# A change to a kernel

A Trainium2 kernel in raw Bass. Each change is traced through the code before it is run; then its result is given, and at the end why.

## The inputs

From the reference program:

~~~python
kernel_name = 'mk_adaln_attn_ffn_d1_seqx_r8_685fd6'
~~~

The reference program's inputs, by name, type and shape:

~~~text
x: float32 [128, 32, 256]
cond_2048: float32 [128, 256]
L0_cond_W_ih: float32 [256, 768]
L0_cond_W_hh: float32 [256, 768]
L0_cond_b_ih: float32 [768]
L0_cond_b_hh: float32 [768]
L0_attn_Wq: float32 [256, 256]
L0_attn_bq: float32 [256]
L0_attn_Wk: float32 [256, 256]
L0_attn_bk: float32 [256]
L0_attn_Wv: float32 [256, 256]
L0_attn_bv: float32 [256]
L0_attn_Wo: float32 [256, 256]
L0_attn_bo: float32 [256]
L0_cond2_coupling: float32 [256, 256]
L0_cond2_bias: float32 [256]
L0_ffn_w_gate: float32 [832, 256]
L0_ffn_w_up: float32 [832, 256]
L0_ffn_w_down: float32 [256, 832]
~~~

## The kernel

This version passes the check below. Parts that the changes do not touch are left out, as marked.

~~~python
import math
from contextlib import ExitStack
import concourse.bass as bass
from concourse import mybir
F32 = mybir.dt.float32
BF16 = mybir.dt.bfloat16
FP16 = mybir.dt.float16
F32R = mybir.dt.float32r
ALU = mybir.AluOpType
ACT = mybir.ActivationFunctionType
X = mybir.AxisListType.X
T = 32
B = 128
NI = 832
NK = 7
DT = 0.01
EPSILON = 0.08
ALPHA = 0.7
BETA = 0.8
CLAMP = 20.0
HALF = 1536.0
MAGIC = 12582912.0 + 0x6600
TINY = 1e-5
def bulk_units():
    first = [("gi", 0, m) for m in range(6)]
    at_step = []
    for t in range(T):
        n, i = divmod(t, 2)
        here = [("gi", n + 1, 3 * i + m) for m in range(3)] if n < 15 else []
        here += [("qk", n - 1, 2 * i + m) for m in range(2)] if n > 0 else []
        at_step.append(here)
    last = [("qk", 15, i) for i in range(4)]
    number = {u: i for i, u in enumerate(first + sum(at_step, []) + last)}
    return first, at_step, last, number
def build(nc, xT, condT, wih, whh, bih, bhh, wq, wk, wv, wo, bqkvo, coupT, cbias, wgT, wuT, wdT, out):
    c = DT / 2
    K1 = EPSILON * c
    A = K1 * BETA
    SH = ALPHA / BETA
    n2 = 1 - A + A * A
    n3 = 1 - 2 * A * n2
    U = 3 / K1
# ... lines 43 to 50 left out
    with ExitStack() as ctx:
        def sb(name, shape, dt=F32):
            return ctx.enter_context(nc.sbuf_tensor(name, shape, dt))
        def sem(name):
            return ctx.enter_context(nc.semaphore(name))
        PS = ctx.enter_context(nc.psum_tensor("PS", [128, 8, 512], F32))
        x_s = sb("x_s", [128, 2, T * B])
# ... lines 58 to 60 left out
        cond = sb("cond", [128, 2, B])
# ... lines 62 to 67 left out
        ba = sb("ba", [128, 4, 2])
        cb = sb("cb", [128, 2])
# ... lines 70 to 72 left out
        wsum = sb("wsum", [128, 4])
        wmean = sb("wmean", [128, 4])
        wscale = sb("wscale", [128, 4])
        big = sb("big", [128, 8256])
        kp = lambda d: d.rearrange("(k p) n -> p k n", p=128)
        halves = lambda a: a.rearrange("p (k n) -> p k n", k=2)
        two = lambda a: a.rearrange("p (m n) -> p m n", m=2)
        raw = lambda a: a.bitcast(F32R)
        flat = lambda a: a.rearrange("p k n -> p (k n)")
# ... lines 82 to 91 left out
        w_src = [stages[0][:, 0:2 * NI], stages[1][:, 0:2 * NI], stages[2]]
        w_dst = [flat(wg_q), flat(wu_q), flat(wd_q)]
# ... lines 94 to 102 left out
        PR, PN, PZ = PS[:, 0, 0:256], PS[:, 1, 0:256], PS[:, 2, 0:256]
        cut = lambda at, n: halves(part[:, at:at + n])
        v_hi, v_lo = ([cut(at, 1024), cut(at + 2048, 1024)] for at in (0, 1024))
        wv_hi, wv_lo, wo_hi, wo_lo = cut(5120, 512), cut(5632, 512), cut(8192, 512), cut(8704, 512)
        f_hi, f_lo = ([a] * 7 + [b] for a, b in ((cut(6144, 1024), v_hi[0]), (cut(7168, 1024), v_lo[0])))
        Vs = [big[:, 1024 * r:1024 * (r + 1)].rearrange("p (g n) -> p g n", g=4) for r in range(2)]
        PT = [big[:, 2048 + 2048 * r:4096 + 2048 * r].rearrange("p (u n) -> p u n", u=16) for r in range(2)]
        Sc, Sm, Ee, Pn = (big[:, 6144 + 512 * i:6656 + 512 * i].rearrange("p (u n) -> p u n", u=16)
                          for i in range(4))
        mx, sm, ri = (big[:, 8192 + 16 * i:8208 + 16 * i] for i in range(3))
        banks = PS[:, 0:4, :].rearrange("p g n -> p (g n)").rearrange("p (u n) -> p u n", u=16)
        feats = PS[:, 5:7, :].rearrange("p g n -> p (g n)").rearrange("p (g k n) -> p g k n", g=4, k=2)
        bc = lambda v: v.rearrange("p (u o) -> p u o", o=1).broadcast_to([128, 16, 32])
        quads = [slice(32 * j, 32 * j + 32) for j in range(4)]
        unit = lambda g, hd: (hd % 2) * 8 + g * 2 + hd // 2
        out_bank = lambda i, m: {(6, 1): 0, (7, 0): 1, (7, 1): 3}.get((i, m), 7)
        pos = [0]
        h_all = flat(h_s[:, :, :])
        areas = [h_all[:, 2240:4096], h_all[:, 5888:8192], flat(q_s[:, :, :]), big[:, :]]
        def take(n):
            if pos[0] + n > areas[0].shape[1]:
                areas.pop(0)
                pos[0] = 0
            at = pos[0]
            pos[0] += n
            return areas[0][:, at:at + n]
        coupU = halves(take(512))
        id_q1, id_s2, id_z3 = (take(128) for _ in range(3))
        qn = [take(256) for _ in range(2)]
        pn = [take(256) for _ in range(2)]
# ... lines 133 to 140 left out
        hf = take(NK * 128)
        sm_ = take(64)
        wvec = take(8)
        mag = take(2)
        qiT = halves(take(128).bitcast(BF16))
        hqT = take(NK * 64).bitcast(BF16).rearrange("p (k n) -> p k n", k=NK)
        bfh = lambda bank, a, n: PS[:, bank, a:a + n // 2].bitcast(FP16)
# ... lines 148 to 151 left out
        drive = k_s[:, 0, 1792:3840].rearrange("p (r k n) -> p r k n", r=2, k=2)
        I_at = lambda t: drive[:, t // 4 % 2, :, t % 4 * B:(t % 4 + 1) * B]
        x1n = [k_s[:, 1, 1792 + 256 * r:2048 + 256 * r] for r in range(2)]
        by416 = lambda a: a.rearrange("p (s n) -> p s n", s=2)
        q_at = lambda i, a, n=1: sm_[:, 8 * (i % 4) + a:8 * (i % 4) + a + n]
        h_at = lambda i, a, n=1: sm_[:, 32 + 8 * (i % 4) + a:32 + 8 * (i % 4) + a + n]
        wide = lambda a, n: a.broadcast_to([128, n])
# ... lines 159 to 162 left out
        ld_b, ld_whh, ld_cond, ld_ba, ld_wqk, ld_wv, ld_cb = (
            sem(n) for n in ("ld_b", "ld_whh", "ld_cond", "ld_ba", "ld_wqk", "ld_wv", "ld_cb"))
# ... lines 165 to 174 left out
        s_wv, s_vs0, s_wo, s_zero, s_vhi, s_split = (
            sem(n) for n in ("s_wv", "s_vs0", "s_wo", "s_zero", "s_vhi", "s_split"))
        s_S, s_Vp, s_pv, s_o = sem("s_S"), sem("s_Vp"), sem("s_pv"), sem("s_o")
        s_V, s_sc, s_e, s_fhi = sem("s_V"), sem("s_sc"), sem("s_e"), sem("s_fhi")
        s_mx, s_sm, s_sum, s_ri, s_P, s_PT, s_F, s_add = (
            sem(n) for n in ("s_mx", "s_sm", "s_sum", "s_ri", "s_P", "s_PT", "s_F", "s_add"))
        s_wz, s_abs, s_wsum, s_wmean, s_wrec, s_wup, s_wlow, s_wq, s_wd = (
            sem(n) for n in ("s_wz", "s_abs", "s_wsum", "s_wmean", "s_wrec", "s_wup", "s_wlow", "s_wq", "s_wd"))
        s_q0, s_cb, s_mag, s_cp = sem("s_q0"), sem("s_cb"), sem("s_mag"), sem("s_cp")
        s_x1t, s_x1k, s_dr = sem("s_x1t"), sem("s_x1k"), sem("s_dr")
        s_th, s_sq, s_w, s_ps, s_next, s_seed = (sem(n) for n in ("s_th", "s_sq", "s_w", "s_ps", "s_next", "s_seed"))
# ... lines 186 to 190 left out
        s_red, s_tq, s_s1, s_hN, s_mxh, s_thh, s_s2, s_osc, s_out, s_wvec = (
            sem(n) for n in ("s_red", "s_tq", "s_s1", "s_hN", "s_mxh", "s_thh", "s_s2", "s_osc", "s_out", "s_wvec"))
# ... lines 193 to 196 left out
        def slot_free(e, u):
            if number[u] >= 5:
                kind, a, b = numbered[number[u] - 5]
                if kind == "gi":
                    e.wait_ge(s_gi, 6 * a + b + 1)
                else:
                    e.wait_ge(s_qk, 4 * a + b + 1)
# ... lines 204 to 242 left out
        def tensor(pe):
# ... lines 244 to 310 left out
            def scores(i):
                if i:
                    pe.wait_ge(s_sc, i)
                else:
                    pe.wait_ge(s_qk, 62)
                    pe.wait_ge(s_qka, 2)
                for g in range(4):
                    for hd in range(4):
                        a, kk, at, u = 64 * (hd % 2), hd // 2, (4 * i + g) * 128, unit(g, hd)
                        r = pe.matmul(PS[:, u // 4, u % 4 * 128:(u % 4 + 1) * 128], q_s[a:a + 64, kk, at:at + 128],
                                      k_s[a:a + 64, kk, at:at + 128], start=True, stop=True)
                r.then_inc(s_S, 1)
            def values(i, hf):
# ... lines 324 to 329 left out
                if (i, hf) != (0, 0):
                    pe.wait_ge(s_V, 2 * i + hf)
                for g in (2 * hf, 2 * hf + 1):
                    passes = [(x[:, k, g * 128:(g + 1) * 128], w[:, k, :]) for k in range(2)
# ... lines 334 to 337 left out
                r.then_inc(s_Vp, 1)
            def feats_of(i):
                pe.wait_ge(s_V, 2 * i + 2)
                if i:
                    pe.wait_ge(s_F, i)
                pe.wait_ge(s_PT, i + 1)
                for g in range(4):
                    for hd in range(4):
                        a, off = 64 * (hd % 2), ((g % 2) * 2 + hd // 2) * 128
                        r = pe.matmul(PS[a:a + 64, 5 + g // 2, off:off + 128], Vs[i % 2][:, g, hd * 64:(hd + 1) * 64],
                                      PT[i % 2][:, unit(g, hd), :], start=True, stop=True)
                r.then_inc(s_pv, 1)
            def weight_sum(w):
                pe.wait_ge(s_abs, w + 1)
                pe.matmul(PS[:, 7, w:w + 1], ones[:, :], wsum[:, w:w + 1], start=True, stop=True).then_inc(s_wsum, 1)
            def project(i, m):
                bank, ms = out_bank(i, m), slice(m * 128, (m + 1) * 128)
                if (i, m) == (0, 0):
                    pe.wait_ge(s_wo, 2)
                elif m == 0 and i in (3, 4, 5):
                    pe.wait_ge(s_wmean, i - 2)
                elif bank == 7:
                    pe.wait_ge(s_add, 2 * i + m)
                else:
                    pe.wait_ge(s_sc, 8)
                pe.wait_ge(s_F, i + 1)
                passes = [(w[:, k, ms], x[:, k, :]) for k in range(2)
                          for w, x in ((wo_lo, f_hi[i]), (wo_hi, f_lo[i]), (wo_hi, f_hi[i]))]
                for n, (w, x) in enumerate(passes):
                    r = pe.matmul(PS[:, bank, :], raw(w), raw(x), start=n == 0, stop=n == 5)
                r.then_inc(s_o, 1)
            for i in range(10):
                if i < 8:
# ... lines 371 to 374 left out
                if i >= 2:
                    if i in (5, 6, 7):
                        pe.wait_ge(s_add, 2 * (i - 2))
                        weight_sum(i - 5)
                    project(i - 2, 0)
# ... lines 380 to 385 left out
            def add(m, w, x):
                return pe.matmul(PS[:, m, 0:128], w, x, start=False, stop=True, skip_group_check=True)
            def coupled(slot, scale=None, x=None):
                pe.wait_ge(s_seed, 2 * slot + 1)
                pe.wait_ge(s_th, 2 * slot + 1)
                add(0, coupU[:, 0, 0:128], cm(th, 0))
                pe.wait_ge(s_seed, 2 * slot + 2)
                add(1, coupU[:, 0, 128:256], cm(th, 0))
                pe.wait_ge(s_th, 2 * slot + 2)
                for m in range(2):
                    r = add(m, coupU[:, 1, m * 128:(m + 1) * 128], cm(th, 1))
                    if x is not None:
                        r = add(m, scale, cm(x, m))
                    r.then_inc(s_ps, 1)
            pe.wait_ge(s_cp, 4)
            for t in range(T + 4):
# ... lines 402 to 427 left out
                if 0 <= t - 3 < T:
                    i = t - 3
                    if i:
                        pe.wait_ge(s_osc, i)
                        pe.wait_ge(s_x1k, i)
                    else:
                        pe.wait_ge(s_wd, 2)
                    pe.wait_ge(s_hqT, i + 1)
                    for k in range(NK):
                        r = pe.matmul(po, hqT[0:pk[k], k, :], wd_q[0:pk[k], k, :], start=k == 0, stop=k == NK - 1)
# ... lines 438 to 475 left out
        def scalar(ac):
            def gi_out(u):
                kind, n, m = u
                if n == 0 and m == 0:
                    ac.wait_ge(s_bg, 2)
                ac.wait_ge(s_bulk, number[u] + 1)
                ac.activation(gi[:, n % 2, m, :], bulk_bank(u), ACT.Identity, bias=bg[:, m:m + 1]).then_inc(s_gi, 1)
# ... lines 483 to 510 left out
            def keep_values(i, hf):
                if i >= 2 and hf == 0:
                    ac.wait_ge(s_pv, i - 1)
                ac.wait_ge(s_Vp, 2 * i + hf + 1)
                ac.activation(Vs[i % 2][:, 2 * hf:2 * hf + 2, :].rearrange("p g n -> p (g n)"), PS[:, 4, :],
                              ACT.Copy).then_inc(s_V, 1)
            def keep_scores(i):
                if i:
                    ac.wait_ge(s_sm, i)
                ac.wait_ge(s_S, i + 1)
                for r in quads:
                    o = ac.activation(Sc[r], banks[r, :, r], ACT.Copy, scale=0.5)
                o.then_inc(s_sc, 1)
            def keep_feats(i):
                four = lambda a, kk: a[:, kk, :].rearrange("p (g n) -> p g n", g=4)
                if 0 < i < 7:
                    ac.wait_ge(s_o, 2 * i)
                ac.wait_ge(s_pv, i + 1)
                for kk in range(2):
                    o = ac.activation(raw(four(f_hi[i], kk)), feats[:, :, kk, :], ACT.Identity,
                                      bias=ba[:, 2, kk:kk + 1])
                o.then_inc(s_fhi, 1)
            def weight_abs(w):
                ac.wait_ge(ld_wd if w == 2 else ld_w[w], 32 if w == 2 else 16)
                if w == 1:
                    ac.wait_ge(s_Vp, 8)
                if w == 2:
                    ac.wait_ge(s_wz, 1)
                    ac.wait_ge(s_Vp, 10)
                ac.activation(w_dst[w], w_src[w], ACT.Abs, accum_out=wsum[:, w:w + 1]).then_inc(s_abs, 1)
            for i in range(9):
                if i == 8:
                    keep_feats(7)
                if i < 8:
                    keep_scores(i)
                    keep_values(i, 0)
                    if i:
                        ac.wait_ge(s_P, i)
                    ac.wait_ge(s_sm, i + 1)
                    ac.activation(Ee, Sm, ACT.Exp).then_inc(s_e, 1)
# ... lines 551 to 553 left out
                    if i == 0:
                        ac.wait_ge(ld_wo, 16)
                        ac.activation(raw(wo_hi), wo_s, ACT.Copy).then_inc(s_wo, 1)
                if 1 <= i < 8:
                    keep_feats(i - 1)
            def drive_block(n, k):
                ac.activation(drive[:, n % 2, k, :], x_s[:, k, n * 512:(n + 1) * 512], ACT.Identity,
                              bias=cb[:, k:k + 1], scale=U).then_inc(s_dr, 1)
            def stage(slot):
                s = slot % 4
                src = qn[slot // 4 % 2] if s == 0 else qs[s - 1]
                for m in range(2):
                    if slot == 0:
                        ac.wait_ge(s_q0, 1)
                    elif s == 0:
                        ac.wait_ge(s_q, slot // 2 - 1 + m)
                    else:
                        ac.wait_ge(s_next, 2 * slot - 1 + m)
                    ac.activation(cm(th, m), cm(src, m), ACT.Tanh).then_inc(s_th, 1)
                ac.activation(sqP, src, ACT.Square, scale=math.sqrt(cube[s])).then_inc(s_sq, 1)
            ac.wait_ge(s_cb, 1)
            ac.wait_ge(s_add, 16)
            for k in range(2):
                drive_block(0, k)
            for t in range(T + 4):
                rk = t < T
                if rk:
                    stage(4 * t)
                if 0 <= t - 3 < T:
                    i = t - 3
                    ac.wait_ge(s_s2, i + 1)
                    ac.activation(hf[:, 0:NI], hN[i % 2], ACT.Identity, scale=h_at(i, 4), bias=mag[:, 0:1]).then_inc(s_hf, 1)
                if rk:
                    stage(4 * t + 1)
                if 0 <= t - 1 < T:
                    i = t - 1
                    if i == 0:
                        ac.wait_ge(s_mag, 2)
                    ac.wait_ge(s_s1, i + 1)
                    ac.activation(qf, pq, ACT.Identity, scale=q_at(i, 4), bias=mag[:, 0:1]).then_inc(s_qf, 1)
# ... lines 594 to 616 left out
                if 0 <= t - 1 < T:
                    i = t - 1
                    ac.wait_ge(s_tq, i + 1)
                    ac.wait_ge(s_gate, i + 1)
                    ac.activation(by416(sg), pg, ACT.Silu, scale=q_at(i, 2)).then_inc(s_sg, 1)
                if 0 <= t - 3 < T:
                    i = t - 3
                    if i >= 2:
                        ac.wait_ge(s_st[i % 2], 16 * (i // 2))
                    ac.wait_ge(s_down, i + 1)
                    ac.wait_ge(s_x1t, min(i + 2, T))
                    ac.activation(ob[i % 2], po, ACT.Copy, scale=h_at(i, 2)).then_inc(s_osc, 1)
        def vector(ve):
            ve.wait_ge(ld_b, 32)
            ve.tensor_tensor(bg[:, 0:4], bi[:, 0:4], bh[:, 0:4], ALU.add).then_inc(s_bg, 1)
            ve.tensor_copy(bg[:, 4:6], bi[:, 4:6]).then_inc(s_bg, 1)
            for i in range(3):
                ve.wait_ge(ld_wih[i], 16)
            ve.tensor_copy(raw(wih_hi), wih_s).then_inc(s_wih, 1)
            ve.wait_ge(ld_x0[1], 32)
            ve.tensor_copy(raw(x_hi[1]), x_s[:, :, 256:512]).then_inc(s_x1, 1)
            ve.wait_ge(s_x1, 1)
            ve.tensor_tensor(raw(x_lo[1]), x_s[:, :, 256:512], x_hi[1], ALU.subtract).then_inc(s_x1, 1)
            ve.wait_ge(s_wih, 1)
            ve.tensor_tensor(raw(wih_lo), wih_s, wih_hi, ALU.subtract).then_inc(s_wih, 1)
# ... lines 642 to 645 left out
            def qk_out(u):
                kind, j, i = u
                w, m = divmod(i, 2)
                dst = (q_s, k_s)[w][:, m, :].rearrange("p (b t) -> p t b", t=T)[:, 2 * j:2 * j + 2, :]
                if j == 0 and i == 0:
                    ve.wait_ge(ld_ba, 16)
                ve.wait_ge(s_bulk, number[u] + 1)
                ve.tensor_scalar(dst, bulk_bank(u).rearrange("p (t b) -> p t b", t=2), ba[:, w, m:m + 1], None,
                                 ALU.add).then_inc(s_qk, 1)
# ... lines 655 to 706 left out
            def maximum(i):
                ve.wait_ge(s_sc, i + 1)
                ve.tensor_reduce(mx, Sc, X, ALU.max).then_inc(s_mx, 1)
                if i:
                    ve.wait_ge(s_e, i)
                ve.wait_ge(s_mx, i + 1)
                ve.tensor_tensor(Sm, Sc, bc(mx), ALU.subtract).then_inc(s_sm, 1)
            def normal(i):
                ve.wait_ge(s_e, i + 1)
                ve.tensor_reduce(sm, Ee, X, ALU.add).then_inc(s_sum, 1)
                ve.wait_ge(s_sum, i + 1)
                ve.reciprocal(ri, sm).then_inc(s_ri, 1)
                ve.wait_ge(s_ri, i + 1)
                ve.tensor_tensor(Pn, Ee, bc(ri), ALU.mult).then_inc(s_P, 1)
            def turn(i):
                if i < 2:
                    ve.wait_ge(s_zero, i + 1)
                else:
                    ve.wait_ge(s_pv, i - 1)
                ve.wait_ge(s_P, i + 1)
                for r in quads:
                    o = ve.transpose(PT[i % 2][r, :, r], Pn[r, :, :])
                o.then_inc(s_PT, 1)
            def keep_feats(i):
                four = lambda a, kk: a[:, kk, :].rearrange("p (g n) -> p g n", g=4)
                ve.wait_ge(s_fhi, i + 1)
                for kk in range(2):
                    o = ve.scalar_tensor_tensor(raw(four(f_lo[i], kk)), feats[:, :, kk, :], ba[:, 2, kk:kk + 1],
                                                four(f_hi[i], kk), ALU.add, ALU.subtract)
                o.then_inc(s_F, 1)
            def residual(i, m):
                xd = x_s[:, m, :].rearrange("p (t b) -> p t b", b=B)[:, :, 16 * i:16 * i + 16]
                ve.wait_ge(s_o, 2 * i + m + 1)
                ve.scalar_tensor_tensor(xd, PS[:, out_bank(i, m), :].rearrange("p (b t) -> p t b", t=T),
                                        ba[:, 3, m:m + 1], xd, ALU.add, ALU.add).then_inc(s_add, 1)
            def weight_mean(w):
                ve.wait_ge(s_wsum, w + 1)
                ve.tensor_scalar(wmean[:, w:w + 1], PS[:, 7, w:w + 1], 1.0 / (NI * 256), TINY, ALU.mult,
                                 ALU.max).then_inc(s_wmean, 1)
            def weight_scale(w):
                ve.wait_ge(s_wmean, w + 1)
                ve.reciprocal(wscale[:, w:w + 1], wmean[:, w:w + 1]).then_inc(s_wrec, 1)
                ve.wait_ge(s_wrec, w + 1)
                ve.tensor_scalar(w_dst[w], w_src[w], wscale[:, w:w + 1], 0.5, ALU.mult, ALU.is_gt).then_inc(s_wup, 1)
            def weight_lower(w):
                ve.wait_ge(s_wup, w + 1)
                ve.tensor_scalar(w_src[w], w_src[w], wscale[:, w:w + 1], -0.5, ALU.mult, ALU.is_lt).then_inc(s_wlow, 1)
            def weight_half(at):
                ve.wait_ge(s_wlow, 3)
                ve.tensor_tensor(w_dst[2][:, at:at + 896], w_dst[2][:, at:at + 896], w_src[2][:, at:at + 896],
                                 ALU.subtract).then_inc(s_wd, 1)
            for i in range(10):
                if i == 9:
                    condf = flat(cond[:, :, :])
                    ve.wait_ge(s_split, 7)
                    ve.wait_ge(s_S, 8)
                    ve.tensor_copy(qn[0], condf)
                    ve.tensor_scalar(pn[0], condf, SH, U, ALU.subtract, ALU.mult).then_inc(s_q0, 1)
                    ve.wait_ge(ld_cb, 16)
                    ve.tensor_scalar(cb[:, :], cb[:, :], SH, U, ALU.subtract, ALU.mult).then_inc(s_cb, 1)
                if i == 8:
                    keep_feats(7)
                if i in (5, 6, 7):
                    weight_mean(i - 5)
                if i < 8:
                    maximum(i)
                if i == 1:
                    ve.wait_ge(s_wo, 1)
                    ve.tensor_tensor(raw(wo_lo), wo_s, wo_hi, ALU.subtract).then_inc(s_wo, 1)
                if i >= 2:
                    residual(i - 2, 0)
                if i < 8:
                    normal(i)
                if i >= 2:
                    residual(i - 2, 1)
                if i < 8:
                    turn(i)
                if 1 <= i < 8:
                    keep_feats(i - 1)
                if i == 5:
                    weight_scale(0)
                if i == 6:
                    weight_lower(0)
                if i == 7:
                    weight_scale(1)
                if i == 8:
                    weight_lower(1)
                if i == 3:
                    ve.wait_ge(s_Vp, 8)
                    ve.memset(stages[2][64:128, 1536:1792], 0.0).then_inc(s_wz, 1)
            ve.wait_ge(s_pv, 8)
            ve.memset(mag, MAGIC).then_inc(s_mag, 1)
            ve.memset(hf[:, NI:NK * 128], MAGIC).then_inc(s_mag, 1)
            ve.wait_ge(s_wmean, 3)
            ve.memset(wvec, 1.0 / 127.0).then_inc(s_wvec, 1)
            ve.wait_ge(s_wvec, 1)
            ve.tensor_scalar(wvec[:, 1:3], wmean[:, 0:2], 1.0 / 127.0, None, ALU.mult).then_inc(s_wvec, 1)
            ve.tensor_scalar(wvec[:, 4:5], wmean[:, 2:3], 1.0 / 127.0, None, ALU.mult).then_inc(s_wvec, 1)
            def seed_1(t):
                if t:
                    ve.wait_ge(s_p, t)
                else:
                    ve.wait_ge(s_add, 16)
                ve.wait_ge(s_dr, 2 * (t // 4) + 2)
                for m in range(2):
                    if t:
                        ve.wait_ge(s_next, 8 * t - 1 + m)
                    ve.tensor_tensor(PS[:, m, 0:128], I_at(t)[:, m], cm(pn[t % 2], m), ALU.subtract).then_inc(s_seed, 1)
            def seed_2(t):
                for m in range(2):
                    ve.wait_ge(s_next, 8 * t + 1 + m)
                    ve.scalar_tensor_tensor(PS[:, m, 0:128], cm(pn[t % 2], m), -(1 - A), I_at(t)[:, m], ALU.mult,
                                            ALU.add).then_inc(s_seed, 1)
            def seed_3(t):
                ve.wait_ge(s_W3, t + 1)
                for m in range(2):
                    ve.wait_ge(s_next, 8 * t + 3 + m)
                    ve.scalar_tensor_tensor(PS[:, m, 0:128], cm(qn[t % 2], m), (1 + 2 * A * kap) / (2 * c4), cm(W3, m),
                                            ALU.mult, ALU.add).then_inc(s_seed, 1)
            def seed_4(t):
                ve.wait_ge(s_dq, t + 1)
                ve.wait_ge(s_WZ, t + 1)
                for m in range(2):
                    ve.wait_ge(s_next, 8 * t + 5 + m)
                    ve.scalar_tensor_tensor(PS[:, m, 0:128], cm(dq, m), 1 / c4, cm(WZ, m), ALU.mult,
                                            ALU.add).then_inc(s_seed, 1)
            def cubic(slot, src):
                s = slot % 4
                ve.wait_ge(s_sq, slot + 1)
                ve.scalar_tensor_tensor(w_, sqP, cube[s] * own[s], src, ALU.subtract, ALU.mult).then_inc(s_w, 1)
            def nexts(slot, dst):
                ve.wait_ge(s_w, slot + 1)
                for m in range(2):
                    ve.wait_ge(s_ps, 2 * slot + m + 1)
                    ve.scalar_tensor_tensor(dst(m), PS[:, m, 0:128], of_ps[slot % 4], cm(w_, m), ALU.mult,
                                            ALU.subtract).then_inc(s_next, 1)
            for t in range(T + 4):
                q = qn[t % 2]
                rk = t < T
                def product(i, g):
                    at = slice(g * 416, (g + 1) * 416)
                    ve.scalar_tensor_tensor(hN[i % 2][:, at], pg[:, g], q_at(i, 3), sg[:, at], ALU.mult,
                                            ALU.mult).then_inc(s_hN, 1)
                if rk:
                    seed_1(t)
# ... lines 852 to 857 left out
                if 0 <= t - 1 < T:
                    i = t - 1
                    ve.wait_ge(s_turnq, i + 1)
                    ve.tensor_reduce(q_at(i, 0), pq, X, ALU.max, apply_absolute_value=True).then_inc(s_red, 1)
                if rk:
                    cubic(4 * t, q)
                if 0 <= t - 1 < T:
                    ve.wait_ge(s_red, t)
                    if t == 1:
                        ve.wait_ge(s_wvec, 3)
                    ve.scalar_tensor_tensor(q_at(i, 1, 3), wide(q_at(i, 0), 3), TINY, wvec[:, 0:3], ALU.max,
                                            ALU.mult).then_inc(s_tq, 1)
                if rk:
                    nexts(4 * t, lambda m: cm(qs[0], m))
# ... lines 872 to 874 left out
                    ve.wait_ge(s_tq, t)
                    ve.reciprocal(q_at(t - 1, 4), q_at(t - 1, 1)).then_inc(s_s1, 1)
                if t == 0:
                    weight_scale(2)
                if t < T - 1:
                    ve.wait_ge(s_t1, t + 1)
                    ve.wait_ge(s_next, 8 * t + 2)
                    ve.scalar_tensor_tensor(t2, t1, horner[1], qs[0], ALU.mult, ALU.add).then_inc(s_t2, 1)
                if 0 <= t - 2 < T:
                    product(t - 2, 1)
# ... lines 885 to 887 left out
                if rk:
                    seed_3(t)
                if t == 0:
                    weight_lower(2)
                if 0 <= t - 2 < T:
                    i = t - 2
                    ve.wait_ge(s_hN, 2 * i + 2)
                    ve.tensor_reduce(h_at(i, 0), hN[i % 2], X, ALU.max, apply_absolute_value=True).then_inc(s_mxh, 1)
                if rk:
                    cubic(4 * t + 2, qs[1])
                if 0 <= t - 2 < T:
                    ve.wait_ge(s_mxh, i + 1)
                    ve.scalar_tensor_tensor(h_at(i, 1, 2), wide(h_at(i, 0), 2), TINY, wvec[:, 3:5], ALU.max,
                                            ALU.mult).then_inc(s_thh, 1)
                if rk:
                    nexts(4 * t + 2, lambda m: cm(qs[2], m))
                if rk:
                    seed_4(t)
                if t == 0:
                    weight_half(0)
                if t < T - 1:
                    ve.wait_ge(s_t2, t + 1)
                    ve.wait_ge(s_next, 8 * t + 4)
                    ve.scalar_tensor_tensor(t3, t2, horner[2], qs[1], ALU.mult, ALU.add).then_inc(s_t3, 1)
                if 0 <= t - 2 < T:
                    ve.wait_ge(s_thh, i + 1)
                    ve.reciprocal(h_at(i, 4), h_at(i, 1)).then_inc(s_s2, 1)
                if t < T - 1:
                    ve.wait_ge(s_t3, t + 1)
                    ve.wait_ge(s_next, 8 * t + 6)
                    ve.scalar_tensor_tensor(t4, t3, horner[3], qs[2], ALU.mult, ALU.add).then_inc(s_t4, 1)
                if rk:
                    cubic(4 * t + 3, qs[2])
                    nexts(4 * t + 3, lambda m: PS[:, m, 128:256])
                    for m in range(2):
                        ve.wait_ge(s_next, 8 * t + 7 + m)
                        ve.tensor_scalar(cm(qn[(t + 1) % 2], m), PS[:, m, 128:256], CLAMP, -CLAMP, ALU.min,
                                         ALU.max).then_inc(s_q, 1)
                if t == 0:
                    weight_half(896)
        def gpsimd(po_):
            po_.memset(ones[:, :], 1.0).then_inc(s_const, 1)
            po_.memset(ident[:, :], 0.0).then_inc(s_const, 1)
# ... lines 931 to 954 left out
            for i in range(9):
                if i < 7:
                    src, hi, lo = h_s[:, :, (i + 1) * 512:(i + 2) * 512], v_hi[(i + 1) % 2], v_lo[(i + 1) % 2]
                    if i:
                        po_.wait_ge(s_Vp, 2 * i)
                    po_.tensor_copy(raw(hi), src).then_inc(s_vhi, 1)
                    if i == 0:
                        po_.wait_ge(s_bulk, number[last[-1]] + 1)
                    po_.wait_ge(s_vhi, i + 1)
                    po_.tensor_tensor(raw(lo), src, hi, ALU.subtract).then_inc(s_split, 1)
                if i == 6:
                    po_.wait_ge(s_wlow, 1)
                    po_.tensor_tensor(w_dst[0], w_dst[0], w_src[0], ALU.subtract).then_inc(s_wq, 1)
                if i == 8:
                    po_.wait_ge(ld_coup, 16)
                    po_.wait_ge(s_Vp, 16)
                    po_.tensor_scalar(coupU, coup, U, 0.0, ALU.mult, ALU.add).then_inc(s_cp, 1)
                    for dst, f in ((id_q1, (1 - kap) / c4), (id_s2, -kap / c4), (id_z3, (2 - 2 * kap) / c4)):
                        po_.tensor_scalar(dst, ident[:, :], f, 0.0, ALU.mult, ALU.add).then_inc(s_cp, 1)
                    po_.wait_ge(s_wlow, 2)
                    po_.tensor_tensor(w_dst[1], w_dst[1], w_src[1], ALU.subtract).then_inc(s_wq, 1)
            for t in range(T + 4):
                p, q = pn[t % 2], qn[t % 2]
                if t < T:
                    if t:
                        po_.wait_ge(s_p, t)
                    else:
                        po_.wait_ge(s_q0, 1)
                    if t < T - 1:
                        po_.tensor_scalar(v1, p, horner[0], 0.0, ALU.mult, ALU.add).then_inc(s_v1, 1)
                    po_.tensor_scalar(u3, p, -n2, 0.0, ALU.mult, ALU.add).then_inc(s_u3, 1)
                    po_.wait_ge(s_seed, 8 * t + 2)
                    if t < T - 1:
                        if t:
                            po_.wait_ge(s_q, 2 * t)
                        po_.wait_ge(s_v1, t + 1)
                        po_.tensor_tensor(t1, v1, q, ALU.add).then_inc(s_t1, 1)
                    po_.tensor_scalar(uz, p, -n3, 0.0, ALU.mult, ALU.add).then_inc(s_uz, 1)
                    if t < T - 1:
                        po_.wait_ge(s_t2, t + 1)
                    else:
                        po_.wait_ge(s_seed, 8 * t + 4)
                    po_.wait_ge(s_dr, 2 * (t // 4) + 2)
                    po_.wait_ge(s_u3, t + 1)
                    po_.tensor_tensor(two(W3), two(u3), I_at(t), ALU.add).then_inc(s_W3, 1)
                    po_.tensor_tensor(dq, qs[0], q, ALU.subtract).then_inc(s_dq, 1)
                    po_.wait_ge(s_seed, 8 * t + 6)
                    po_.wait_ge(s_uz, t + 1)
                    po_.tensor_tensor(two(WZ), two(uz), I_at(t), ALU.add).then_inc(s_WZ, 1)
                if 0 <= t - 4 < T:
                    i = t - 4
# ... lines 1006 to 1018 left out
def kernel(x, cond_2048, L0_cond_W_ih, L0_cond_W_hh, L0_cond_b_ih, L0_cond_b_hh, L0_attn_Wq, L0_attn_bq,
# ... lines 1020 to 1025 left out
    def cols(b):
        return np.asarray(b).reshape(-1, 128).T
# ... lines 1028 to 1040 left out
    args = [nc.dram_tensor(k, v.shape, mb.dt.from_np(v.dtype), kind="ExternalInput").ap() for k, v in arrays.items()]
    out = nc.dram_tensor("out", (128, 32, 256), mb.dt.float32, kind="ExternalOutput").ap()
# ... lines 1043 to 1046 left out
~~~

## The check

Each version is built for the chip and then run in the instruction-level simulator with its race detector on. The run must end, and the outputs must be finite and agree with the reference within bounds. A version can fail by a data race, a semaphore race, a deadlock, NaN or inf, wrong values, a read of memory that it has not written, or a refusal by the build. The simulator fills memory that was never written with NaN and refuses most reads of bytes that still belong to an earlier tile. The race detector takes semaphore waits and drains, with what follows from them, as order. Queue order serves between TensorE's matmuls and transposes, except in the row-tile case below; on another engine it does not order a compute instruction's write after an earlier compute instruction's read, whatever the distance. It also counts as data races, when nothing orders them, two engines on one PSUM bank and 32-partition quadrant, reads included; two matmuls from different row tiles of one tiling mode into one bank and quadrant; and two Pool instructions in which different Q7 cores both read or both write the same 16 partitions, the cores being counted from each operand's start partition. A wait on an engine's compute instruction covers its earlier compute instructions. Most reads of SBUF or PSUM bytes last written under another tensor's name are refused, padding included.

## Change 1, to the kernel above

~~~diff
--- before.py
+++ after.py
@@ -73,6 +73,7 @@
         wsum = sb("wsum", [128, 4])
         wmean = sb("wmean", [128, 4])
         wscale = sb("wscale", [128, 4])
+        mag = sb("mag", [128, 2])
         big = sb("big", [128, 8256])
         kp = lambda d: d.rearrange("(k p) n -> p k n", p=128)
         halves = lambda a: a.rearrange("p (k n) -> p k n", k=2)
@@ -111,11 +112,11 @@
                           for i in range(4))
         mx, sm, ri = (big[:, 8192 + 16 * i:8208 + 16 * i] for i in range(3))
         banks = PS[:, 0:4, :].rearrange("p g n -> p (g n)").rearrange("p (u n) -> p u n", u=16)
-        feats = PS[:, 5:7, :].rearrange("p g n -> p (g n)").rearrange("p (g k n) -> p g k n", g=4, k=2)
+        feats = [PS[:, 5:7, :]] * 7 + [PS[:, 3:5, :]]
         bc = lambda v: v.rearrange("p (u o) -> p u o", o=1).broadcast_to([128, 16, 32])
         quads = [slice(32 * j, 32 * j + 32) for j in range(4)]
         unit = lambda g, hd: (hd % 2) * 8 + g * 2 + hd // 2
-        out_bank = lambda i, m: {(6, 1): 0, (7, 0): 1, (7, 1): 3}.get((i, m), 7)
+        out_bank = lambda i, m: {(5, 1): 2, (6, 1): 0, (7, 0): 1, (7, 1): 2}.get((i, m), 7)
         pos = [0]
         h_all = flat(h_s[:, :, :])
         areas = [h_all[:, 2240:4096], h_all[:, 5888:8192], flat(q_s[:, :, :]), big[:, :]]
@@ -141,7 +142,6 @@
         hf = take(NK * 128)
         sm_ = take(64)
         wvec = take(8)
-        mag = take(2)
         qiT = halves(take(128).bitcast(BF16))
         hqT = take(NK * 64).bitcast(BF16).rearrange("p (k n) -> p k n", k=NK)
         bfh = lambda bank, a, n: PS[:, bank, a:a + n // 2].bitcast(FP16)
@@ -152,6 +152,7 @@
         drive = k_s[:, 0, 1792:3840].rearrange("p (r k n) -> p r k n", r=2, k=2)
         I_at = lambda t: drive[:, t // 4 % 2, :, t % 4 * B:(t % 4 + 1) * B]
         x1n = [k_s[:, 1, 1792 + 256 * r:2048 + 256 * r] for r in range(2)]
+        drive_done = lambda t: 2 * (t // 4) + 4 if t else 2
         by416 = lambda a: a.rearrange("p (s n) -> p s n", s=2)
         q_at = lambda i, a, n=1: sm_[:, 8 * (i % 4) + a:8 * (i % 4) + a + n]
         h_at = lambda i, a, n=1: sm_[:, 32 + 8 * (i % 4) + a:32 + 8 * (i % 4) + a + n]
@@ -178,8 +179,8 @@
         s_V, s_sc, s_e, s_fhi = sem("s_V"), sem("s_sc"), sem("s_e"), sem("s_fhi")
         s_mx, s_sm, s_sum, s_ri, s_P, s_PT, s_F, s_add = (
             sem(n) for n in ("s_mx", "s_sm", "s_sum", "s_ri", "s_P", "s_PT", "s_F", "s_add"))
-        s_wz, s_abs, s_wsum, s_wmean, s_wrec, s_wup, s_wlow, s_wq, s_wd = (
-            sem(n) for n in ("s_wz", "s_abs", "s_wsum", "s_wmean", "s_wrec", "s_wup", "s_wlow", "s_wq", "s_wd"))
+        s_wz, s_abs, s_wsum, s_wmean, s_wrec, s_wrnd, s_wtop, s_wq, s_wd = (
+            sem(n) for n in ("s_wz", "s_abs", "s_wsum", "s_wmean", "s_wrec", "s_wrnd", "s_wtop", "s_wq", "s_wd"))
         s_q0, s_cb, s_mag, s_cp = sem("s_q0"), sem("s_cb"), sem("s_mag"), sem("s_cp")
         s_x1t, s_x1k, s_dr = sem("s_x1t"), sem("s_x1k"), sem("s_dr")
         s_th, s_sq, s_w, s_ps, s_next, s_seed = (sem(n) for n in ("s_th", "s_sq", "s_w", "s_ps", "s_next", "s_seed"))
@@ -338,13 +339,15 @@
                 r.then_inc(s_Vp, 1)
             def feats_of(i):
                 pe.wait_ge(s_V, 2 * i + 2)
-                if i:
-                    pe.wait_ge(s_F, i)
+                if i == 7:
+                    pe.wait_ge(s_sc, 8)
+                elif i:
+                    pe.wait_ge(s_F, 2 * i)
                 pe.wait_ge(s_PT, i + 1)
                 for g in range(4):
                     for hd in range(4):
-                        a, off = 64 * (hd % 2), ((g % 2) * 2 + hd // 2) * 128
-                        r = pe.matmul(PS[a:a + 64, 5 + g // 2, off:off + 128], Vs[i % 2][:, g, hd * 64:(hd + 1) * 64],
+                        a = 64 * (hd % 2)
+                        r = pe.matmul(feats[i][a:a + 64, hd // 2, g * 128:(g + 1) * 128], Vs[i % 2][:, g, hd * 64:(hd + 1) * 64],
                                       PT[i % 2][:, unit(g, hd), :], start=True, stop=True)
                 r.then_inc(s_pv, 1)
             def weight_sum(w):
@@ -356,15 +359,19 @@
                     pe.wait_ge(s_wo, 2)
                 elif m == 0 and i in (3, 4, 5):
                     pe.wait_ge(s_wmean, i - 2)
+                elif (i, m) == (6, 0):
+                    pe.wait_ge(s_add, 11)
+                elif (i, m) == (7, 1):
+                    pe.wait_ge(s_add, 12)
                 elif bank == 7:
                     pe.wait_ge(s_add, 2 * i + m)
                 else:
                     pe.wait_ge(s_sc, 8)
-                pe.wait_ge(s_F, i + 1)
-                passes = [(w[:, k, ms], x[:, k, :]) for k in range(2)
-                          for w, x in ((wo_lo, f_hi[i]), (wo_hi, f_lo[i]), (wo_hi, f_hi[i]))]
-                for n, (w, x) in enumerate(passes):
-                    r = pe.matmul(PS[:, bank, :], raw(w), raw(x), start=n == 0, stop=n == 5)
+                for k in range(2):
+                    pe.wait_ge(s_F, 2 * i + k + 1)
+                    passes = [(w[:, k, ms], x[:, k, :]) for w, x in ((wo_lo, f_hi[i]), (wo_hi, f_lo[i]), (wo_hi, f_hi[i]))]
+                    for n, (w, x) in enumerate(passes):
+                        r = pe.matmul(PS[:, bank, :], raw(w), raw(x), start=k == 0 and n == 0, stop=k == 1 and n == 2)
                 r.then_inc(s_o, 1)
             for i in range(10):
                 if i < 8:
@@ -431,7 +438,7 @@
                         pe.wait_ge(s_osc, i)
                         pe.wait_ge(s_x1k, i)
                     else:
-                        pe.wait_ge(s_wd, 2)
+                        pe.wait_ge(s_wd, 1)
                     pe.wait_ge(s_hqT, i + 1)
                     for k in range(NK):
                         r = pe.matmul(po, hqT[0:pk[k], k, :], wd_q[0:pk[k], k, :], start=k == 0, stop=k == NK - 1)
@@ -522,14 +529,12 @@
                     o = ac.activation(Sc[r], banks[r, :, r], ACT.Copy, scale=0.5)
                 o.then_inc(s_sc, 1)
             def keep_feats(i):
-                four = lambda a, kk: a[:, kk, :].rearrange("p (g n) -> p g n", g=4)
                 if 0 < i < 7:
                     ac.wait_ge(s_o, 2 * i)
                 ac.wait_ge(s_pv, i + 1)
                 for kk in range(2):
-                    o = ac.activation(raw(four(f_hi[i], kk)), feats[:, :, kk, :], ACT.Identity,
-                                      bias=ba[:, 2, kk:kk + 1])
-                o.then_inc(s_fhi, 1)
+                    ac.activation(raw(f_hi[i][:, kk, :]), feats[i][:, kk, :], ACT.Identity,
+                                  bias=ba[:, 2, kk:kk + 1]).then_inc(s_fhi, 1)
             def weight_abs(w):
                 ac.wait_ge(ld_wd if w == 2 else ld_w[w], 32 if w == 2 else 16)
                 if w == 1:
@@ -538,12 +543,20 @@
                     ac.wait_ge(s_wz, 1)
                     ac.wait_ge(s_Vp, 10)
                 ac.activation(w_dst[w], w_src[w], ACT.Abs, accum_out=wsum[:, w:w + 1]).then_inc(s_abs, 1)
+            def weight_round(w):
+                if w == 0:
+                    ac.wait_ge(s_mag, 1)
+                ac.wait_ge(s_wrec, w + 1)
+                ac.activation(w_src[w], w_src[w], ACT.Identity, scale=wscale[:, w:w + 1],
+                              bias=mag[:, 0:1]).then_inc(s_wrnd, 1)
             for i in range(9):
                 if i == 8:
                     keep_feats(7)
                 if i < 8:
                     keep_scores(i)
                     keep_values(i, 0)
+                    if i in (5, 6):
+                        weight_round(i - 5)
                     if i:
                         ac.wait_ge(s_P, i)
                     ac.wait_ge(s_sm, i + 1)
@@ -556,8 +569,8 @@
                         ac.activation(raw(wo_hi), wo_s, ACT.Copy).then_inc(s_wo, 1)
                 if 1 <= i < 8:
                     keep_feats(i - 1)
-            def drive_block(n, k):
-                ac.activation(drive[:, n % 2, k, :], x_s[:, k, n * 512:(n + 1) * 512], ACT.Identity,
+            def drive_block(n, k, a=0, b=512):
+                ac.activation(drive[:, n % 2, k, a:b], x_s[:, k, n * 512 + a:n * 512 + b], ACT.Identity,
                               bias=cb[:, k:k + 1], scale=U).then_inc(s_dr, 1)
             def stage(slot):
                 s = slot % 4
@@ -570,15 +583,21 @@
                     else:
                         ac.wait_ge(s_next, 2 * slot - 1 + m)
                     ac.activation(cm(th, m), cm(src, m), ACT.Tanh).then_inc(s_th, 1)
+                if slot == 0:
+                    ac.wait_ge(s_F, 16)
                 ac.activation(sqP, src, ACT.Square, scale=math.sqrt(cube[s])).then_inc(s_sq, 1)
-            ac.wait_ge(s_cb, 1)
-            ac.wait_ge(s_add, 16)
-            for k in range(2):
-                drive_block(0, k)
             for t in range(T + 4):
                 rk = t < T
                 if rk:
                     stage(4 * t)
+                if t == 0:
+                    weight_round(2)
+                    ac.wait_ge(s_cb, 1)
+                    ac.wait_ge(s_add, 16)
+                    for k in range(2):
+                        drive_block(0, k, 0, 128)
+                    for k in range(2):
+                        drive_block(0, k, 128, 512)
                 if 0 <= t - 3 < T:
                     i = t - 3
                     ac.wait_ge(s_s2, i + 1)
@@ -627,6 +646,7 @@
                     ac.wait_ge(s_x1t, min(i + 2, T))
                     ac.activation(ob[i % 2], po, ACT.Copy, scale=h_at(i, 2)).then_inc(s_osc, 1)
         def vector(ve):
+            ve.memset(mag[:, :], MAGIC).then_inc(s_mag, 1)
             ve.wait_ge(ld_b, 32)
             ve.tensor_tensor(bg[:, 0:4], bi[:, 0:4], bh[:, 0:4], ALU.add).then_inc(s_bg, 1)
             ve.tensor_copy(bg[:, 4:6], bi[:, 4:6]).then_inc(s_bg, 1)
@@ -728,12 +748,10 @@
                     o = ve.transpose(PT[i % 2][r, :, r], Pn[r, :, :])
                 o.then_inc(s_PT, 1)
             def keep_feats(i):
-                four = lambda a, kk: a[:, kk, :].rearrange("p (g n) -> p g n", g=4)
-                ve.wait_ge(s_fhi, i + 1)
                 for kk in range(2):
-                    o = ve.scalar_tensor_tensor(raw(four(f_lo[i], kk)), feats[:, :, kk, :], ba[:, 2, kk:kk + 1],
-                                                four(f_hi[i], kk), ALU.add, ALU.subtract)
-                o.then_inc(s_F, 1)
+                    ve.wait_ge(s_fhi, 2 * i + kk + 1)
+                    ve.scalar_tensor_tensor(raw(f_lo[i][:, kk, :]), feats[i][:, kk, :], ba[:, 2, kk:kk + 1],
+                                            f_hi[i][:, kk, :], ALU.add, ALU.subtract).then_inc(s_F, 1)
             def residual(i, m):
                 xd = x_s[:, m, :].rearrange("p (t b) -> p t b", b=B)[:, :, 16 * i:16 * i + 16]
                 ve.wait_ge(s_o, 2 * i + m + 1)
@@ -746,68 +764,61 @@
             def weight_scale(w):
                 ve.wait_ge(s_wmean, w + 1)
                 ve.reciprocal(wscale[:, w:w + 1], wmean[:, w:w + 1]).then_inc(s_wrec, 1)
-                ve.wait_ge(s_wrec, w + 1)
-                ve.tensor_scalar(w_dst[w], w_src[w], wscale[:, w:w + 1], 0.5, ALU.mult, ALU.is_gt).then_inc(s_wup, 1)
-            def weight_lower(w):
-                ve.wait_ge(s_wup, w + 1)
-                ve.tensor_scalar(w_src[w], w_src[w], wscale[:, w:w + 1], -0.5, ALU.mult, ALU.is_lt).then_inc(s_wlow, 1)
-            def weight_half(at):
-                ve.wait_ge(s_wlow, 3)
-                ve.tensor_tensor(w_dst[2][:, at:at + 896], w_dst[2][:, at:at + 896], w_src[2][:, at:at + 896],
-                                 ALU.subtract).then_inc(s_wd, 1)
-            for i in range(10):
-                if i == 9:
-                    condf = flat(cond[:, :, :])
-                    ve.wait_ge(s_split, 7)
-                    ve.wait_ge(s_S, 8)
-                    ve.tensor_copy(qn[0], condf)
-                    ve.tensor_scalar(pn[0], condf, SH, U, ALU.subtract, ALU.mult).then_inc(s_q0, 1)
-                    ve.wait_ge(ld_cb, 16)
-                    ve.tensor_scalar(cb[:, :], cb[:, :], SH, U, ALU.subtract, ALU.mult).then_inc(s_cb, 1)
-                if i == 8:
-                    keep_feats(7)
-                if i in (5, 6, 7):
+            def weight_top(w):
+                ve.wait_ge(s_wrnd, w + 1)
+                ve.tensor_scalar(w_dst[w], w_src[w], MAGIC, 1.0, ALU.subtract, ALU.min).then_inc(s_wtop, 1)
+            def weight_quant(w):
+                ve.wait_ge(s_wtop, w + 1)
+                ve.tensor_scalar(w_dst[w], w_dst[w], -1.0, None, ALU.max).then_inc(s_wd if w == 2 else s_wq, 1)
+            def start_values():
+                condf = flat(cond[:, :, :])
+                ve.wait_ge(s_split, 7)
+                ve.wait_ge(s_S, 8)
+                ve.tensor_copy(qn[0], condf)
+                ve.tensor_scalar(pn[0], condf, SH, U, ALU.subtract, ALU.mult).then_inc(s_q0, 1)
+                ve.wait_ge(ld_cb, 16)
+                ve.tensor_scalar(cb[:, :], cb[:, :], SH, U, ALU.subtract, ALU.mult).then_inc(s_cb, 1)
+                ve.memset(hf[:, NI:NK * 128], MAGIC).then_inc(s_mag, 1)
+                ve.memset(wvec, 1.0 / 127.0).then_inc(s_wvec, 1)
+                ve.wait_ge(s_wvec, 1)
+                ve.tensor_scalar(wvec[:, 1:3], wmean[:, 0:2], 1.0 / 127.0, None, ALU.mult).then_inc(s_wvec, 1)
+                ve.tensor_scalar(wvec[:, 4:5], wmean[:, 2:3], 1.0 / 127.0, None, ALU.mult).then_inc(s_wvec, 1)
+            for i in range(8):
+                if i >= 5:
                     weight_mean(i - 5)
-                if i < 8:
-                    maximum(i)
+                    weight_scale(i - 5)
+                maximum(i)
                 if i == 1:
                     ve.wait_ge(s_wo, 1)
                     ve.tensor_tensor(raw(wo_lo), wo_s, wo_hi, ALU.subtract).then_inc(s_wo, 1)
-                if i >= 2:
+                if 2 <= i < 7:
                     residual(i - 2, 0)
-                if i < 8:
-                    normal(i)
-                if i >= 2:
+                normal(i)
+                if 2 <= i < 7:
                     residual(i - 2, 1)
-                if i < 8:
-                    turn(i)
-                if 1 <= i < 8:
+                turn(i)
+                if i >= 1:
                     keep_feats(i - 1)
-                if i == 5:
-                    weight_scale(0)
-                if i == 6:
-                    weight_lower(0)
-                if i == 7:
-                    weight_scale(1)
-                if i == 8:
-                    weight_lower(1)
                 if i == 3:
                     ve.wait_ge(s_Vp, 8)
                     ve.memset(stages[2][64:128, 1536:1792], 0.0).then_inc(s_wz, 1)
-            ve.wait_ge(s_pv, 8)
-            ve.memset(mag, MAGIC).then_inc(s_mag, 1)
-            ve.memset(hf[:, NI:NK * 128], MAGIC).then_inc(s_mag, 1)
-            ve.wait_ge(s_wmean, 3)
-            ve.memset(wvec, 1.0 / 127.0).then_inc(s_wvec, 1)
-            ve.wait_ge(s_wvec, 1)
-            ve.tensor_scalar(wvec[:, 1:3], wmean[:, 0:2], 1.0 / 127.0, None, ALU.mult).then_inc(s_wvec, 1)
-            ve.tensor_scalar(wvec[:, 4:5], wmean[:, 2:3], 1.0 / 127.0, None, ALU.mult).then_inc(s_wvec, 1)
+                if i == 6:
+                    weight_top(0)
+                    weight_quant(0)
+            residual(5, 0)
+            residual(5, 1)
+            start_values()
+            weight_top(1)
+            weight_quant(1)
+            keep_feats(7)
+            residual(6, 0)
+            residual(6, 1)
             def seed_1(t):
                 if t:
                     ve.wait_ge(s_p, t)
                 else:
                     ve.wait_ge(s_add, 16)
-                ve.wait_ge(s_dr, 2 * (t // 4) + 2)
+                ve.wait_ge(s_dr, drive_done(t))
                 for m in range(2):
                     if t:
                         ve.wait_ge(s_next, 8 * t - 1 + m)
@@ -840,6 +851,9 @@
                     ve.wait_ge(s_ps, 2 * slot + m + 1)
                     ve.scalar_tensor_tensor(dst(m), PS[:, m, 0:128], of_ps[slot % 4], cm(w_, m), ALU.mult,
                                             ALU.subtract).then_inc(s_next, 1)
+            cubic(0, qn[0])
+            residual(7, 0)
+            residual(7, 1)
             for t in range(T + 4):
                 q = qn[t % 2]
                 rk = t < T
@@ -859,7 +873,7 @@
                     i = t - 1
                     ve.wait_ge(s_turnq, i + 1)
                     ve.tensor_reduce(q_at(i, 0), pq, X, ALU.max, apply_absolute_value=True).then_inc(s_red, 1)
-                if rk:
+                if 0 < t < T:
                     cubic(4 * t, q)
                 if 0 <= t - 1 < T:
                     ve.wait_ge(s_red, t)
@@ -875,7 +889,7 @@
                     ve.wait_ge(s_tq, t)
                     ve.reciprocal(q_at(t - 1, 4), q_at(t - 1, 1)).then_inc(s_s1, 1)
                 if t == 0:
-                    weight_scale(2)
+                    weight_top(2)
                 if t < T - 1:
                     ve.wait_ge(s_t1, t + 1)
                     ve.wait_ge(s_next, 8 * t + 2)
@@ -888,7 +902,7 @@
                 if rk:
                     seed_3(t)
                 if t == 0:
-                    weight_lower(2)
+                    weight_quant(2)
                 if 0 <= t - 2 < T:
                     i = t - 2
                     ve.wait_ge(s_hN, 2 * i + 2)
@@ -903,8 +917,6 @@
                     nexts(4 * t + 2, lambda m: cm(qs[2], m))
                 if rk:
                     seed_4(t)
-                if t == 0:
-                    weight_half(0)
                 if t < T - 1:
                     ve.wait_ge(s_t2, t + 1)
                     ve.wait_ge(s_next, 8 * t + 4)
@@ -923,8 +935,6 @@
                         ve.wait_ge(s_next, 8 * t + 7 + m)
                         ve.tensor_scalar(cm(qn[(t + 1) % 2], m), PS[:, m, 128:256], CLAMP, -CLAMP, ALU.min,
                                          ALU.max).then_inc(s_q, 1)
-                if t == 0:
-                    weight_half(896)
         def gpsimd(po_):
             po_.memset(ones[:, :], 1.0).then_inc(s_const, 1)
             po_.memset(ident[:, :], 0.0).then_inc(s_const, 1)
@@ -962,17 +972,12 @@
                         po_.wait_ge(s_bulk, number[last[-1]] + 1)
                     po_.wait_ge(s_vhi, i + 1)
                     po_.tensor_tensor(raw(lo), src, hi, ALU.subtract).then_inc(s_split, 1)
-                if i == 6:
-                    po_.wait_ge(s_wlow, 1)
-                    po_.tensor_tensor(w_dst[0], w_dst[0], w_src[0], ALU.subtract).then_inc(s_wq, 1)
                 if i == 8:
                     po_.wait_ge(ld_coup, 16)
                     po_.wait_ge(s_Vp, 16)
                     po_.tensor_scalar(coupU, coup, U, 0.0, ALU.mult, ALU.add).then_inc(s_cp, 1)
                     for dst, f in ((id_q1, (1 - kap) / c4), (id_s2, -kap / c4), (id_z3, (2 - 2 * kap) / c4)):
                         po_.tensor_scalar(dst, ident[:, :], f, 0.0, ALU.mult, ALU.add).then_inc(s_cp, 1)
-                    po_.wait_ge(s_wlow, 2)
-                    po_.tensor_tensor(w_dst[1], w_dst[1], w_src[1], ALU.subtract).then_inc(s_wq, 1)
             for t in range(T + 4):
                 p, q = pn[t % 2], qn[t % 2]
                 if t < T:
@@ -994,7 +999,7 @@
                         po_.wait_ge(s_t2, t + 1)
                     else:
                         po_.wait_ge(s_seed, 8 * t + 4)
-                    po_.wait_ge(s_dr, 2 * (t // 4) + 2)
+                    po_.wait_ge(s_dr, drive_done(t))
                     po_.wait_ge(s_u3, t + 1)
                     po_.tensor_tensor(two(W3), two(u3), I_at(t), ALU.add).then_inc(s_W3, 1)
                     po_.tensor_tensor(dq, qs[0], q, ALU.subtract).then_inc(s_dq, 1)
~~~

### Trace

1. Hunks in diff order.
- `mag` becomes its own SBUF tensor [128, 2].
- `feats` becomes one view per block: banks 5:7 for i<7, banks 3:5 for i=7. `out_bank` sends (5,1) and (7,1) to bank 2.
- `mag = take(2)` goes; `qiT` and `hqT` move down 2 columns.
- `drive_done(t)` is added; `s_wup`, `s_wlow` become `s_wrnd`, `s_wtop`.
- `feats_of`: i=7 waits `s_sc>=8`, others `s_F>=2i`; bank by `hd//2`, column by `g`.
- `project`: new waits for (6,0) and (7,1); `s_F` waited per k.
- Down projection: `s_wd>=1`.
- ScalarE: `keep_feats` increments `s_fhi` per kk; new `weight_round`; `drive_block` takes a range; `stage(0)` moves ahead of the drive blocks, with `s_F>=16` before the Square.
- VectorE: `mag` memset first; `s_F` per kk; `weight_top`, `weight_quant`, `start_values`; reordered tail; `cubic(0)` hoisted; `drive_done`; `weight_half` removed.
- GpSimd: both weight subtractions and their `s_wlow` waits go; `drive_done`.

2. Arithmetic. MAGIC lies in [2^23, 2^24), where fp32 spacing is 1, so `w*scale + MAGIC` rounds to an integer. Subtracting MAGIC and clamping to [-1, 1] matches `is_gt 0.5` minus `is_lt -0.5`, with ±0.5 rounding to the even value 0. The zeroed pad of `stages[2]` becomes MAGIC and then 0. The feats layout: bank kk holds heads 2kk, 2kk+1 at columns g*128, which equals `f_hi[i][:, kk, :]` (512 wide, one bank). Values agree.

3. Counts. `s_fhi` and `s_F` reach 2i+kk+1 after block i, half kk, and 16 at the end; the waits 2i, 2i+k+1 and 16 fit. `s_add` order stays (0,0)…(7,1), so residual(i,m) gives 2i+m+1. `s_dr`: four increments for block 0; t=0 waits 2 and reads columns 0:128; t=1..3 wait 4; t=4 waits 6, the old 4 plus two. `s_wq` gets 2 and `s_wd` 1. `s_mag` reaches 2 in `start_values`. The consumers of `s_wq` and the later drive blocks themselves are left out.

4. Banks 5 and 6. ScalarE reads bank 5 then 6; VectorE reads bank 5 after `s_fhi>=2i+1`, while ScalarE is on bank 6, and bank 6 after 2i+2. `feats_of(i)` waits `s_F>=2i`, which follows both readers. No two engines share a bank.

5. Banks 3 and 4 for i=7. Bank 3 was read by `keep_scores(7)`, closed by `s_sc>=8`. Bank 4 was read by `keep_values(7,1)`, closed by `s_V>=16`; the values matmuls precede in TensorE order. The dropped `s_F` wait guarded banks 5, 6, which i=7 no longer writes. `f_hi[7]` is `v_hi[0]`; its last TensorE reader precedes `s_pv=8`.

6. Bank 7 and bank 2. (5,0) waits `s_wmean>=3`; `weight_sum(2)` waited `s_add>=10`. (6,0) overwrites bank 7 after `s_add>=11`, the read by residual(5,0). (5,1) writes bank 2 after `s_sc>=8`. (7,1) rewrites bank 2 after `s_add>=12`, residual(5,1). (6,1) and (7,0) use banks 0 and 1 after `s_sc>=8`. Bank 3, busy with feats 7, is no longer an output.

7. Can the tail deadlock? TensorE project(5,·) needs `s_wmean>=3` (start of VectorE i=7), `s_F>=12` (VectorE i=6) and `s_sc>=8`. VectorE `keep_feats(6)` needs ScalarE `keep_feats(6)`, which waits `s_o>=12`, i.e. project(5,1); that needs no `s_add` beyond 10 now. `feats_of(7)` needs `turn(7)` only. VectorE then runs residual(5,·), `start_values` (`s_split>=7`, `s_S>=8`), `weight_top(1)` (`s_wrnd>=2`, ScalarE i=6), `keep_feats(7)`, residual(6,·). `cubic(0)` needs `s_sq>=1`, which needs `s_q0` and `s_F>=16`, both earlier on VectorE. residual(7,·) gives `s_add=16` for the drive blocks, which `seed_1(0)` awaits. `weight_round(0)` at ScalarE i=5 needs `s_wrec>=1`: `weight_mean(0)` ← `weight_sum(0)` ← `s_add>=6`, `s_abs>=1`. The TensorE loop lines 371–374, 380–385 and the `weight_abs` calls (551–553) are left out. No cycle shows in the printed lines.

8. Weight buffers. `weight_round(w)` rewrites `w_src[w]`, read earlier by `weight_abs(w)`: ordered through `s_abs`, `s_wsum`, `s_wmean`, `s_wrec`. `weight_top` waits `s_wrnd`, `weight_quant` waits `s_wtop`. `mag` is written first and covered by `s_mag>=1`, waited at w=0 on the same engine as later uses. `wmean[:, 0:3]` in `start_values` is covered by `ve.wait_ge(s_wmean, 3)` in `weight_scale(2)`.

9. Removed wait: `ve.wait_ge(s_pv, 8)` stood before the memsets of `hf[:, NI:NK*128]` and `wvec`. Which bytes are these? Areas hold 1856, 2304, `q_s` (2×4096 = 8192) and `big`. Printed takes before line 133 total 512+384+1024 = 1920: area 0 takes `coupU`, the three ids, `qn`, `pn[0]` (1664), and `pn[1]` opens area 1. Lines 133–140 are left out, so the place of `hf` cannot be formed. If in `q_s`, the last reader is scores(7), closed by `s_S>=8`. If in `big`, hf's pad and `wvec` sit in the low columns, `Vs` or `PT`. Reaching `big` needs about 10,000 more columns in eight lines.

10. If `hf` is in `big`, is the memset ordered? At `start_values` VectorE has passed `s_fhi>=14`, which follows `s_pv>=7`, and `s_o>=12`. `feats_of(7)` reads `Vs[1]` (1024:2048) and `PT[1]` (4096:6144) and is not covered. `hf` as first take of `big` spans 0:896, `wvec` 960:968, inside `Vs[0]`, last read by `feats_of(6)`: covered. An offset above about 56 columns would push `wvec` into `Vs[1]` and race. The change itself moves `mag` out while keeping these two, and the old `s_pv>=8` wait implies the author saw `big` involved; the exact offset is unprinted.

11. Hoisted `stage(0)`. The Tanh writes `th` after only `s_q0>=1`, which follows `s_S>=8`, `s_split>=7`, `s_pv>=7`; ScalarE's own `keep_feats(7)` waited `s_pv>=8`, covering `Vs` and `PT`. `th` sits in an early area (h_all or `q_s`); h_all columns 5888:7680 and 2240:3584 were split by `s_split>=7`. `sqP` appears to be a PSUM view; the new `s_F>=16` keeps it off banks 3–6 until both readers finish. Were it in bank 7, residual(6,0) would collide, but the definition is left out. The Trainium skill, "PSUM — Partial Sum Buffer", states that any two engines on one bank and quadrant collide, reads included; `cubic(0)` reads `sqP` after `s_sq>=1`, and project(7,·) uses banks 1, 2.

12. Seeds into banks 0, 1 follow `s_add>=16`; `add` accumulates onto bits set by the last full-bank group in those banks, (6,1) and (7,0), whose six passes cover all 512 columns. The drive blocks write `k_s` after `s_add>=16`.

13. Weighing. No printed line gives a certain fault: counts, banks and the wait graph close. The riskiest new accesses are the `hf`/`wvec` memsets without `s_pv>=8`, closed by `ve.wait_ge(s_S, 8)` and `s_fhi>=14` unless they fall in `Vs[1]`, and the early Square into `sqP`, closed by `ac.wait_ge(s_F, 16)`. A data race there is the leading alternative; the forecast is a pass.

Verdict before the run: it passes the check (chance of passing: 62 in 100).

### Result

The version passed the check. It also gave the right result on a Trainium2 chip.

## Why change 1 passed

A near version failed with a data race:

~~~text
PsumBankConflict: PSUM bank conflict (core 0): DVE READ(PS) and the earlier Activation READ(PS) both use PSUM bank 5, partitions 0-31, and nothing orders them: the earlier instruction is Activation instruction #277 and engine DVE is only synchronized with Activation instructions through #276.
Prior Instruction I-5472 : ACT Activation out=[dt.float32r@part_set+6656:[[9216, 128], [1, 512]]] in=[dt.float32@PS_set+2688:[[4096, 128], [256, 4], [1, 128]], dt.float32@ba_set+5:[[8, 128], [1, 1]], 1, 0] func=ActivationFunctionType.Identity  update:S[s_fhi]++1
[cut]
~~~

From that version to this one:

~~~diff
--- before.py
+++ after.py
@@ -113,6 +113,5 @@
         mx, sm, ri = (big[:, 8192 + 16 * i:8208 + 16 * i] for i in range(3))
         banks = PS[:, 0:4, :].rearrange("p g n -> p (g n)").rearrange("p (u n) -> p u n", u=16)
-        feats_in = lambda a: PS[:, a:a + 2, :].rearrange("p g n -> p (g n)").rearrange("p (g k n) -> p g k n", g=4, k=2)
-        feats = [feats_in(5)] * 7 + [feats_in(3)]
+        feats = [PS[:, 5:7, :]] * 7 + [PS[:, 3:5, :]]
         bc = lambda v: v.rearrange("p (u o) -> p u o", o=1).broadcast_to([128, 16, 32])
         quads = [slice(32 * j, 32 * j + 32) for j in range(4)]
@@ -349,5 +348,5 @@
                     for hd in range(4):
                         a = 64 * (hd % 2)
-                        r = pe.matmul(feats[i][a:a + 64, g, hd // 2], Vs[i % 2][:, g, hd * 64:(hd + 1) * 64],
+                        r = pe.matmul(feats[i][a:a + 64, hd // 2, g * 128:(g + 1) * 128], Vs[i % 2][:, g, hd * 64:(hd + 1) * 64],
                                       PT[i % 2][:, unit(g, hd), :], start=True, stop=True)
                 r.then_inc(s_pv, 1)
@@ -531,10 +530,9 @@
                 o.then_inc(s_sc, 1)
             def keep_feats(i):
-                four = lambda a, kk: a[:, kk, :].rearrange("p (g n) -> p g n", g=4)
                 if 0 < i < 7:
                     ac.wait_ge(s_o, 2 * i)
                 ac.wait_ge(s_pv, i + 1)
                 for kk in range(2):
-                    ac.activation(raw(four(f_hi[i], kk)), feats[i][:, :, kk, :], ACT.Identity,
+                    ac.activation(raw(f_hi[i][:, kk, :]), feats[i][:, kk, :], ACT.Identity,
                                   bias=ba[:, 2, kk:kk + 1]).then_inc(s_fhi, 1)
             def weight_abs(w):
@@ -751,9 +749,8 @@
                 o.then_inc(s_PT, 1)
             def keep_feats(i):
-                four = lambda a, kk: a[:, kk, :].rearrange("p (g n) -> p g n", g=4)
                 for kk in range(2):
                     ve.wait_ge(s_fhi, 2 * i + kk + 1)
-                    ve.scalar_tensor_tensor(raw(four(f_lo[i], kk)), feats[i][:, :, kk, :], ba[:, 2, kk:kk + 1],
-                                            four(f_hi[i], kk), ALU.add, ALU.subtract).then_inc(s_F, 1)
+                    ve.scalar_tensor_tensor(raw(f_lo[i][:, kk, :]), feats[i][:, kk, :], ba[:, 2, kk:kk + 1],
+                                            f_hi[i][:, kk, :], ALU.add, ALU.subtract).then_inc(s_F, 1)
             def residual(i, m):
                 xd = x_s[:, m, :].rearrange("p (t b) -> p t b", b=B)[:, :, 16 * i:16 * i + 16]
~~~

The fragile place is the new per-half handshake in `keep_feats`. ScalarE increments `s_fhi` after each `kk`, and VectorE starts half 0 at `ve.wait_ge(s_fhi, 2 * i + kk + 1)` while ScalarE may still read half 1. The Trainium skill, "PSUM — Partial Sum Buffer", states that two engines on one bank and quadrant collide even when both only read, and even on disjoint columns. The message applies the same rule.

`feats = [PS[:, 5:7, :]] * 7 + [PS[:, 3:5, :]]`, written as `feats[i][a:a + 64, hd // 2, g * 128:(g + 1) * 128]`, gives each half a whole bank. VectorE reads a bank only after ScalarE's increment for that bank.

The near version kept the `(g k n)` view, in which each half spans both banks. I-5472 reads `PS_set+2688`, which is 5·512+128, with `[256, 4], [1, 128]` and bias `ba_set+5`: ScalarE's `kk = 1` read, two pieces in bank 5 and two in bank 6. The VectorE read, synchronized only through #276, is likely the `kk = 0` `scalar_tensor_tensor`; its operands are cut from the message.

The original kernel had the same view, protected by one `o.then_inc(s_fhi, 1)` after both halves and `ve.wait_ge(s_fhi, i + 1)`. The near version on a chip: not run.

The trace in hindsight. Step 4 decided it, with the layout from step 2: half `kk` owns one bank, so `s_fhi>=2i+1` suffices. Step 13 ranked other accesses as riskier.

Step 11 is true but too narrow in "columns 5888:7680 and 2240:3584 were split by `s_split>=7`": the seventh increment is i=6, reading `h_s[:, :, 3584:4096]`, so the cover runs to 4096 and 8192. Step 7 is false in "`feats_of(7)` needs `turn(7)` only": it also waits for ScalarE at `s_V>=16` and `s_sc>=8`, as step 5 says.

Steps 9 and 10 (place of `hf` and `wvec`), step 11 (`th`, `sqP`), step 7 (TensorE loop, `weight_abs` calls) and step 5 (last reader of `v_hi[0]`) rested on left-out lines or guesses. The pass settles them for the check: no race from the dropped `s_pv>=8` wait or the early Square, and no deadlock.

To carry over. When a ScalarE-to-VectorE handshake over a PSUM view is split into per-piece increments, work out which banks each piece's access pattern touches; the pieces that can be read at the same time must lie in different banks or quadrants, not merely in different columns.
